# A change to a kernel

A Trainium2 kernel in raw Bass. Each change is traced through the code before it is run; then its result is given, and at the end why.

## The inputs

The reference program's inputs, by name, type and shape:

~~~text
x: float32 [32, 256, 256]
cond_1024: float32 [32, 256]
L0_cond_router_w: float32 [8, 256]
L0_cond_router_t_w: float32 [8, 256]
L0_cond_router_bias: float32 [8]
L0_cond_sw1: float32 [512, 256]
L0_cond_sw3: float32 [512, 256]
L0_cond_sw2: float32 [256, 512]
L0_cond_rw1: float32 [8, 128, 256]
L0_cond_rw2: float32 [8, 256, 128]
L1_cond_Wx: float32 [256, 256]
L1_cond_Wh: float32 [256, 256]
L1_cond_b: float32 [256]
~~~

## The kernel

This version passes the check below.

~~~python
from contextlib import ExitStack
import concourse.bass as bass
from concourse import mybir
F32 = mybir.dt.float32
F32R = mybir.dt.float32r
BF16 = mybir.dt.bfloat16
F16 = mybir.dt.float16
ALU = mybir.AluOpType
ACT = mybir.ActivationFunctionType
AX = mybir.AxisListType
P = 128
BATCH, TIME, DIM = 32, 256, 256
EXPERTS = 8
HIDDEN_SHARED = 512
STEPS = 16
TOK = STEPS * BATCH
CHUNKS = TIME // STEPS
KT = DIM // P
SHARED = HIDDEN_SHARED // P
BLOCKS = SHARED + EXPERTS
TILES = 2 * SHARED + EXPERTS
LAG = 4
EPS = 1e-9
H_SCALE = 2.0 ** 12
W_SCALE = 2.0 ** 13
PRODUCTS = [[0, 1], [0]]
EXPONENT = 0x7F800000
BIAS_ROWS = 96
RING = [0, 1, 2] * 5 + [1]
W1, W3, W2, R1, R2, WX = 0, 1024, 2048, 3072, 5120, 7168
W_COLS = 7680
GROUP = 1024
GROUPS = [(a, min(a + GROUP, W_COLS)) for a in range(0, W_COLS, GROUP)]
WH, COND, RW, RT, RB, RANK = 0, 512, 576, 592, 608, 616
S_COLS = 624
DOWN = {0: [(10, (0, 1), 1)], 1: [(11, (0, 1), 1)],
        4: [(0, (0,), 0)], 5: [(0, (1,), 0)], 6: [(1, (0,), 0)], 7: [(1, (1,), 0)],
        8: [(2, (0, 1), 0)], 9: [(3, (0, 1), 0)],
        **{10 + e: [(4 + e, (0, 1), 0)] for e in range(6)}}
ROUTER_OPS = 27
SCALE_OPS, WH_OPS, B_OPS = 5, 5, 11
LOGIT_OPS = 3
def moe_rnn(nc, x_in, w_in, s_in, b_in, scratch, out):
    with ExitStack() as ctx:
        def sb(name, shape, dt=F32):
            return ctx.enter_context(nc.sbuf_tensor(name, shape, dt))
        def pb(name, shape):
            return ctx.enter_context(nc.psum_tensor(name, shape, F32))
        def sem(name):
            return ctx.enter_context(nc.semaphore(name))
        w_raw = sb("w_raw", [P, W_COLS - 4 * GROUP])
        w_hi = sb("w_hi", [P, W_COLS], F32R)
        w_lo = sb("w_lo", [P, W_COLS], F32R)
        small = sb("small", [P, S_COLS])
        x = [sb(f"x{p}", [P, KT, TOK]) for p in range(2)]
        x_hi = [sb(f"x_hi{p}", [P, KT, TOK], F32R) for p in range(2)]
        x_lo = [sb(f"x_lo{p}", [P, KT, TOK], F32R) for p in range(2)]
        x1 = [sb(f"x1_{p}", [P, KT, TOK]) for p in range(2)]
        x1_hi = sb("x1_hi", [P, KT, TOK], F32R)
        x1_lo = sb("x1_lo", [P, KT, TOK], F32R)
        h = [sb(f"h{p}", [P, KT, TOK]) for p in range(2)]
        h_part = [[sb(f"h_part{n}_{s}", [P, KT, BATCH], F16) for s in range(2)] for n in range(2)]
        wh_part = [sb(f"wh_part{n}", [P, KT * DIM], F16) for n in range(2)]
        row_max = sb("row_max", [P, 1])
        wh_max = sb("wh_max", [P, 1])
        wh_inv = sb("wh_inv", [P, 1])
        x_factor = sb("x_factor", [P, 1])
        tanh_scale = sb("tanh_scale", [P, 1])
        wh_rest = sb("wh_rest", [P, KT * DIM])
        b_raw = sb("b_raw", [BIAS_ROWS, DIM])
        b_part = [sb(f"b_part{n}", [BIAS_ROWS, DIM], BF16) for n in range(3)]
        b_rows = sb("b_rows", [BIAS_ROWS, DIM], BF16)
        ones = sb("ones", [BIAS_ROWS, TOK], BF16)
        gate_bc = [sb(f"gate_bc{p}", [P, EXPERTS, TOK]) for p in range(2)]
        g = [sb(f"g{i}", [P, TOK]) for i in range(2)]
        u = sb("u", [P, TOK])
        hs = [sb(f"hs{i}", [P, TOK]) for i in range(2)]
        hs_hi = [sb(f"hs_hi{i}", [P, TOK], F32R) for i in range(3)]
        hs_lo = [sb(f"hs_lo{i}", [P, TOK], F32R) for i in range(3)]
        rw_pad = sb("rw_pad", [P, KT, P], F32R)
        t_bias = sb("t_bias", [BATCH, EXPERTS])
        route_t = sb("route_t", [BATCH, STEPS, 32])
        logit = sb("logit", [BATCH, STEPS, EXPERTS])
        score = sb("score", [BATCH, STEPS, EXPERTS])
        sel = sb("sel", [BATCH, STEPS, EXPERTS])
        hit = sb("hit", [BATCH, STEPS, EXPERTS])
        first = sb("first", [BATCH, STEPS, EXPERTS])
        second = sb("second", [BATCH, STEPS, EXPERTS])
        top = sb("top", [BATCH, STEPS])
        den = sb("den", [BATCH, STEPS])
        inv = sb("inv", [BATCH, STEPS])
        big = sb("big", [BATCH, STEPS])
        comb = sb("comb", [BATCH, STEPS, 32])
        comb_t = [sb(f"comb_t{p}", [32, TOK]) for p in range(2)]
        gelu_probe = sb("gelu_probe", [BATCH, 1])
        up = [pb(f"up{i}", [P, TOK]) for i in range(3)]
        acc = [pb(f"acc{m}", [P, TOK]) for m in range(KT)]
        rec = pb("rec", [P, KT, TOK])
        route = pb("route", [P, 512])
        small_loaded = sem("small_loaded")
        w_loaded = [sem(f"w_loaded{i}") for i in range(len(GROUPS))]
        x_loaded = [sem(f"x_loaded{p}") for p in range(2)]
        comb_stored = sem("comb_stored")
        gate_loaded = [sem(f"gate_loaded{p}") for p in range(2)]
        out_stored = [sem(f"out_stored{p}") for p in range(2)]
        w_hi_done = sem("w_hi_done")
        w_lo_done = sem("w_lo_done")
        w_rest_done = sem("w_rest_done")
        rw_cleared = sem("rw_cleared")
        rw_hi_done = sem("rw_hi_done")
        rw_lo_done = sem("rw_lo_done")
        comb_cleared = sem("comb_cleared")
        x_hi_done = sem("x_hi_done")
        x_lo_done = sem("x_lo_done")
        t_bias_done = sem("t_bias_done")
        t_bias_copied = sem("t_bias_copied")
        route_done = sem("route_done")
        score_done = sem("score_done")
        router_step = sem("router_step")
        up_done = sem("up_done")
        down_done = sem("down_done")
        act_done = sem("act_done")
        u_done = sem("u_done")
        hs_done = sem("hs_done")
        hi_done = sem("hi_done")
        lo_done = sem("lo_done")
        x1_done = sem("x1_done")
        x1_hi_done = sem("x1_hi_done")
        x1_lo_done = sem("x1_lo_done")
        wx_done = sem("wx_done")
        rec_done = sem("rec_done")
        h_done = sem("h_done")
        part_done = [sem(f"part{n}_done") for n in range(2)]
        b_loaded = sem("b_loaded")
        row_max_done = sem("row_max_done")
        wh_max_done = sem("wh_max_done")
        scale_step = sem("scale_step")
        wx_scaled = sem("wx_scaled")
        wh_step = sem("wh_step")
        b_step = sem("b_step")
        out_done = sem("out_done")
        block = ctx.enter_context(nc.Block())
        def schedule(eng, prologue, body):
            prologue()
            body(0, 0, new=True, one=False, two=False, nxt=True)
            body(1, 1, new=True, one=True, two=False, nxt=True)
            body(2, 0, new=True, one=True, two=True, nxt=True)
            with eng.Fori(1, CHUNKS // 2 - 1) as pair:
                body(pair * 2 + 1, 1, new=True, one=True, two=True, nxt=True)
                body(pair * 2 + 2, 0, new=True, one=True, two=True, nxt=True)
            body(CHUNKS - 1, 1, new=True, one=True, two=True, nxt=False)
            body(CHUNKS, 0, new=False, one=True, two=True, nxt=False)
            body(CHUNKS + 1, 1, new=False, one=False, two=True, nxt=False)
        def steps_of(c, i, one, two):
            if known(c, CHUNKS - 1):
                if i < LAG:
                    return [(2, STEPS - LAG + i)]
                if i < 8:
                    return [(1, i - LAG)]
                r = i - LAG + (i - 7) // 2
                return [(1, r)] if i % 2 else [(1, r), (1, r + 1)]
            if i < LAG:
                return [(2, STEPS - LAG + i)] if two and not known(c, CHUNKS) else []
            return [(1, i - LAG)] if one else []
        def raw(n):
            a, b = GROUPS[n]
            if R1 <= a < WX:
                return gate_bc[1][:, :, :].rearrange("p e n -> p (e n)")[:, a - R1:b - R1]
            return w_raw[:, a:b] if a < R1 else w_raw[:, a - 4 * GROUP:b - 4 * GROUP]
        def known(c, n):
            return isinstance(c, int) and c == n
        def below(c, n):
            return isinstance(c, int) and c < n
        def nth(c, par):
            return c * 8 + (16 - 8 * par)
        @block.sync
        def _(sp):
            def load_x(c, par):
                sp.dma_start(x[par][:, :, :], x_in[bass.ts(c, P), :].rearrange("p (k n) -> p k n", k=KT)
                             ).then_inc(x_loaded[par], 16)
            def load_w(n):
                a, b = GROUPS[n]
                sp.dma_start(raw(n), w_in[:, a:b]).then_inc(w_loaded[n], 16)
            def gates(c, par):
                sp.wait_ge(router_step, c * ROUTER_OPS + ROUTER_OPS)
                if not below(c, 2):
                    sp.wait_ge(gate_loaded[par], nth(c - 2, par))
                rows = scratch[par * EXPERTS:(par + 1) * EXPERTS, :]
                sp.dma_start(rows, comb_t[par][0:EXPERTS, :]).then_inc(comb_stored, 16)
                sp.wait_ge(comb_stored, c * 16 + 16)
                if not below(c, 2):
                    sp.wait_ge(hs_done, c * BLOCKS - BLOCKS)
                if known(c, 1):
                    sp.wait_ge(w_rest_done, 5)
                flat = rows.rearrange("(o e) n -> o (e n)", o=1)
                sp.dma_start(gate_bc[par][:, :, :].rearrange("p e n -> p (e n)"),
                             flat.broadcast_to([P, EXPERTS * TOK])).then_inc(gate_loaded[par], 16)
            def prologue():
                load_x(0, 0)
                load_w(0)
                load_w(1)
                load_x(1, 1)
                for n in range(2, len(GROUPS)):
                    load_w(n)
            def body(c, par, new, one, two, nxt):
                if known(c, 0):
                    gates(0, 0)
                if nxt and not known(c, 0):
                    sp.wait_ge(x1_done, c * KT)
                    load_x(c + 1, 1 - par)
                if two:
                    sp.wait_ge(out_done, c - 1)
                    sp.dma_start(out[bass.ts(c - 2, P), :].rearrange("p (k n) -> p k n", k=KT),
                                 x1[par][:, :, :]).then_inc(out_stored[par], 16)
                if nxt:
                    gates(c + 1, 1 - par)
            schedule(sp, prologue, body)
            for par in range(2):
                sp.wait_ge(out_stored[par], 16 * (CHUNKS // 2))
        @block.tensor
        def _(pe):
            def three(dst, col, hi, lo, start, stop, inc=None):
                wh, wl = w_hi[:, col:col + P], w_lo[:, col:col + P]
                pe.matmul(dst, wh, hi, start=start, stop=False, skip_group_check=True)
                pe.matmul(dst, wh, lo, start=False, stop=False, skip_group_check=True)
                mm = pe.matmul(dst, wl, hi, start=False, stop=stop, skip_group_check=True)
                if inc is not None:
                    mm.then_inc(inc, 1)
            def router(c, par):
                if known(c, 0):
                    pe.wait_ge(rw_lo_done, 1)
                    pe.wait_ge(t_bias_copied, 1)
                else:
                    pe.wait_ge(router_step, c * ROUTER_OPS + (1 - ROUTER_OPS))
                pe.wait_ge(x_lo_done, c + 1)
                for k in range(KT):
                    for part in (x_hi, x_lo):
                        mm = pe.matmul(route[:, :], rw_pad[:, k, :], part[par][:, k, :],
                                       start=(k == 0 and part is x_hi),
                                       stop=(k == KT - 1 and part is x_lo))
                mm.then_inc(route_done, 1)
            def recur(q, r):
                cols = slice(r * BATCH, (r + 1) * BATCH)
                if known(q, 0) and r == 0:
                    pe.wait_ge(wh_step, 1)
                    for m in range(KT):
                        for k in range(KT):
                            mm = pe.matmul(rec[:, m, cols],
                                           small[:, WH + k * DIM + m * P:WH + k * DIM + (m + 1) * P],
                                           small[:, COND + k * BATCH:COND + (k + 1) * BATCH],
                                           start=False, stop=(k == KT - 1), skip_group_check=True)
                    mm.then_inc(rec_done, 1)
                    return
                if known(q, 0) and r == 1:
                    pe.wait_ge(wh_step, WH_OPS)
                for n in range(2):
                    pe.wait_ge(part_done[n], q * STEPS + r)
                    for m in range(KT):
                        for k in range(KT):
                            for w in PRODUCTS[n]:
                                mm = pe.matmul(rec[:, m, cols],
                                               wh_part[w][:, k * DIM + m * P:k * DIM + (m + 1) * P],
                                               h_part[n][(r - 1) % 2][:, k, :], start=False,
                                               stop=(n == 1 and k == KT - 1 and w == PRODUCTS[1][-1]),
                                               skip_group_check=True)
                mm.then_inc(rec_done, 1)
            def input_part(q):
                if known(q, 0):
                    pe.wait_ge(b_step, B_OPS)
                else:
                    pe.wait_ge(h_done, q * STEPS)
                for m in range(KT):
                    pe.matmul(rec[:, m, :], b_rows[:, m * P:(m + 1) * P], ones[:, :],
                              start=True, stop=False, skip_group_check=True)
                for k in range(KT):
                    pe.wait_ge(x1_lo_done, q * KT + (k + 1))
                    for m in range(KT):
                        last = k == KT - 1 and m == KT - 1
                        three(rec[:, m, :], WX + k * DIM + m * P, x1_hi[:, k, :], x1_lo[:, k, :],
                              False, False, wx_done if last else None)
            def up_waits(c, i):
                back, prev = 0, i - 1
                while RING[prev % TILES] != RING[i]:
                    prev -= 1
                if prev < 0:
                    back, prev = 1, prev + TILES
                if not (known(c, 0) and back):
                    if prev >= 2 * SHARED:
                        pe.wait_ge(act_done, c * BLOCKS + (prev - SHARED + 1 - back * BLOCKS))
                    elif prev % 2:
                        pe.wait_ge(hs_done, c * BLOCKS + (prev // 2 + 1 - back * BLOCKS))
                    else:
                        pe.wait_ge(u_done, c * SHARED + (prev // 2 + 1 - back * SHARED))
                if i == 0:
                    pe.wait_ge(x_lo_done, c + 1)
                if known(c, 0):
                    if i < 2:
                        pe.wait_ge(w_lo_done, i + 1)
                    if i in (8, 12):
                        pe.wait_ge(w_rest_done, i // 4)
            def up_tile(c, i, par, ks):
                if ks[0] == 0:
                    up_waits(c, i)
                for k in ks:
                    if i < 2 * SHARED:
                        col = (W3 if i % 2 else W1) + k * HIDDEN_SHARED + (i // 2) * P
                    else:
                        col = R1 + (i - 2 * SHARED) * DIM + k * P
                    three(up[RING[i]][:, :], col, x_hi[par][:, k, :], x_lo[par][:, k, :],
                          k == 0, k == KT - 1, up_done if k == KT - 1 else None)
            def down(c, b, ms):
                if ms[0] == 0:
                    pe.wait_ge(lo_done, c * BLOCKS + (b + 1))
                    if b == 0 and not known(c, 0):
                        pe.wait_ge(x1_done, c * KT)
                    if known(c, 0) and b in (0, 4, 8):
                        pe.wait_ge(w_rest_done, {0: 1, 4: 4, 8: 5}[b])
                for m in ms:
                    col = (W2 + b * DIM if b < SHARED else R2 + (b - SHARED) * DIM) + m * P
                    three(acc[m][:, :], col, hs_hi[b % 3][:, :], hs_lo[b % 3][:, :],
                          b == 0, b == BLOCKS - 1, down_done if m == KT - 1 else None)
            def prologue():
                pe.wait_ge(small_loaded, 16)
                for k in range(KT):
                    mm = pe.matmul(route[0:BATCH, 0:EXPERTS],
                                   small[:, COND + k * BATCH:COND + (k + 1) * BATCH],
                                   small[:, RT + k * EXPERTS:RT + (k + 1) * EXPERTS],
                                   start=(k == 0), stop=(k == KT - 1))
                mm.then_inc(t_bias_done, 1)
                router(0, 0)
            def body(c, par, new, one, two, nxt):
                for i in range(STEPS):
                    steps = steps_of(c, i, one, two)
                    for back, r in steps[:1]:
                        recur(c - back, r)
                    if new and i == 3:
                        up_tile(c, 3, par, (1,))
                    elif new:
                        up_tile(c, i, par, (0, 1))
                    if new and i == 2:
                        up_tile(c, 3, par, (0,))
                    for back, r in steps[1:]:
                        recur(c - back, r)
                    if i == LAG + 2 and nxt:
                        router(c + 1, 1 - par)
                    for b, ms, back in DOWN.get(i, []):
                        if back and one:
                            down(c - 1, b, ms)
                        if not back and new:
                            down(c, b, ms)
                    if i == LAG - 1 and one:
                        if known(c, 1):
                            pe.wait_ge(w_rest_done, 6)
                        input_part(c - 1)
            schedule(pe, prologue, body)
        @block.scalar
        def _(act):
            def split_w(n):
                a, b = GROUPS[n]
                act.wait_ge(w_loaded[n], 16)
                if n == len(GROUPS) - 1:
                    act.wait_ge(wx_scaled, 1)
                act.copy(w_hi[:, a:b], raw(n)).then_inc(w_hi_done, 1)
            def split_x(c, par):
                act.wait_ge(x_loaded[par], nth(c, par))
                if not below(c, 2):
                    act.wait_ge(up_done, c * TILES - TILES)
                act.copy(x_hi[par][:, :, :], x[par][:, :, :]).then_inc(x_hi_done, 1)
            def squash(c, b):
                tile = 2 * b if b < SHARED else b + SHARED
                act.wait_ge(up_done, c * TILES + (tile + 1))
                if not (known(c, 0) and b < 2):
                    act.wait_ge(hs_done, c * BLOCKS + (b - 1))
                if b < SHARED:
                    ins = act.activation(g[b % 2][:, :], up[RING[tile]][:, :], ACT.Tanh, scale=0.5)
                else:
                    ins = act.activation(g[b % 2][:, :], up[RING[tile]][:, :], ACT.Gelu)
                ins.then_inc(act_done, 1)
            def high(c, b):
                act.wait_ge(hs_done, c * BLOCKS + (b + 1))
                if not (known(c, 0) and b < 3):
                    act.wait_ge(down_done, c * BLOCKS + (b - 2))
                act.copy(hs_hi[b % 3][:, :], hs[b % 2][:, :]).then_inc(hi_done, 1)
            def recur(q, r, par):
                if r == 0 and not below(q, 2):
                    act.wait_ge(out_done, q - 1)
                act.wait_ge(rec_done, q * STEPS + (r + 1))
                if known(q, 0) and r == 0:
                    act.wait_ge(scale_step, SCALE_OPS)
                cols = slice(r * BATCH, (r + 1) * BATCH)
                act.activation(h[par][:, :, cols], rec[:, :, cols], ACT.Tanh, scale=tanh_scale[:, :]
                               ).then_inc(h_done, 1)
            def sigmoid(c):
                act.wait_ge(router_step, c * ROUTER_OPS + LOGIT_OPS)
                act.activation(score[:, :, :], logit[:, :, :], ACT.Sigmoid).then_inc(score_done, 1)
            def load_gelu(c):
                act.wait_ge(score_done, c + 1)
                act.activation(gelu_probe[:, :], score[:, 0, 0:1], ACT.Gelu)
            def prologue():
                act.dma_start(small[:, :], s_in[:, :]).then_inc(small_loaded, 16)
                act.dma_start(b_raw[:, :], b_in.broadcast_to([BIAS_ROWS, DIM])).then_inc(b_loaded, 16)
                act.wait_ge(rw_cleared, 1)
                act.wait_ge(small_loaded, 16)
                act.copy(rw_pad[:, :, 0:EXPERTS],
                         small[:, RW:RW + KT * EXPERTS].rearrange("p (k e) -> p k e", k=KT)
                         ).then_inc(rw_hi_done, 1)
                split_x(0, 0)
                split_w(0)
                split_w(1)
                sigmoid(0)
            def body(c, par, new, one, two, nxt):
                for i in range(STEPS):
                    if i == 0 and one:
                        squash(c - 1, BLOCKS - 1)
                    if new and i in (1, 3, 5, 7):
                        squash(c, i // 2)
                    if new and i > 8:
                        squash(c, SHARED + i - 9)
                    steps = steps_of(c, i, one, two)
                    for back, r in steps[:1]:
                        recur(c - back, r, par if back == 2 else 1 - par)
                    if i == 0 and one:
                        high(c - 1, BLOCKS - 1)
                    if i == 2 and one:
                        for k in range(KT):
                            act.wait_ge(x1_done, c * KT - KT + (k + 1))
                            if not known(c, 1):
                                act.wait_ge(wx_done, c - 1)
                            act.copy(x1_hi[:, k, :], x1[1 - par][:, k, :]).then_inc(x1_hi_done, 1)
                    if new and i in (3, 4, 6, 8):
                        high(c, {3: 0, 4: 1, 6: 2, 8: 3}[i])
                    if new and i > 8:
                        high(c, SHARED + i - 9)
                    for back, r in steps[1:]:
                        recur(c - back, r, par if back == 2 else 1 - par)
                    if i == 4 and nxt:
                        split_x(c + 1, 1 - par)
                    if known(c, 0):
                        if i in (0, 2, 3, 5, 6, 14):
                            split_w({0: 2, 2: 3, 3: 4, 5: 5, 6: 6, 14: 7}[i])
                    if i == 7 and nxt:
                        sigmoid(c + 1)
                    if i == 8 and nxt:
                        load_gelu(c + 1)
            schedule(act, prologue, body)
        @block.gpsimd
        def _(pool):
            pool.memset(rw_pad[:, :, :].bitcast(F32), 0.0).then_inc(rw_cleared, 1)
            pool.memset(comb[:, :, :], 0.0).then_inc(comb_cleared, 1)
            pool.memset(b_rows[:, :], 0.0).then_inc(b_step, 1)
            pool.memset(ones[:, :], 1.0).then_inc(b_step, 1)
            def low_w(n):
                a, b = GROUPS[n]
                pool.wait_ge(w_hi_done, n + 1)
                pool.tensor_tensor(w_lo[:, a:b], raw(n), w_hi[:, a:b].bitcast(F32), ALU.subtract
                                   ).then_inc(w_rest_done, 1)
            low_w(2)
            pool.wait_ge(row_max_done, 1)
            nc.gpsimd.partition_all_reduce(wh_max[:, :], row_max[:, :], P, bass.bass_isa.ReduceOp.max
                                           ).then_inc(wh_max_done, 1)
            for n in range(3, len(GROUPS) - 1):
                low_w(n)
            pool.wait_ge(scale_step, SCALE_OPS)
            pool.wait_ge(w_loaded[-1], 16)
            pool.tensor_scalar(raw(len(GROUPS) - 1), raw(len(GROUPS) - 1), x_factor[:, :], None, ALU.mult
                               ).then_inc(wx_scaled, 1)
            wh = small[:, WH:WH + KT * DIM]
            pool.tensor_scalar(wh, wh, x_factor[:, :], None, ALU.mult).then_inc(wh_step, 1)
            pool.wait_ge(b_loaded, 16)
            pool.tensor_scalar(b_raw[:, :], b_raw[:, :], x_factor[0:BIAS_ROWS, :], None, ALU.mult
                               ).then_inc(b_step, 1)
            pool.wait_ge(wh_step, 1)
            pool.tensor_scalar(wh_rest[:, :], wh, 1.0 / H_SCALE, None, ALU.mult).then_inc(wh_step, 1)
            pool.wait_ge(wh_step, 2)
            pool.tensor_copy(wh_part[0][:, :], wh_rest[:, :]).then_inc(wh_step, 1)
            pool.wait_ge(wh_step, 3)
            pool.tensor_tensor(wh_rest[:, :], wh_rest[:, :], wh_part[0][:, :], ALU.subtract
                               ).then_inc(wh_step, 1)
            pool.wait_ge(wh_step, 4)
            pool.tensor_copy(wh_part[1][:, :], wh_rest[:, :]).then_inc(wh_step, 1)
            for n in range(3):
                pool.wait_ge(b_step, 3 + 2 * n)
                pool.tensor_copy(b_part[n][:, :], b_raw[:, :]).then_inc(b_step, 1)
                if n < 2:
                    pool.wait_ge(b_step, 4 + 2 * n)
                    pool.tensor_tensor(b_raw[:, :], b_raw[:, :], b_part[n][:, :], ALU.subtract
                                       ).then_inc(b_step, 1)
            pool.wait_ge(b_step, 8)
            for n in range(3):
                if n:
                    pool.wait_ge(b_step, 8 + n)
                pool.tensor_copy(b_rows[32 * n:32 * n + 1, :], b_part[n][32 * n:32 * n + 1, :]
                                 ).then_inc(b_step, 1)
            pool.wait_ge(b_step, B_OPS)
            low_w(len(GROUPS) - 1)
        @block.vector
        def _(dve):
            def low_w(n):
                a, b = GROUPS[n]
                dve.wait_ge(w_hi_done, n + 1)
                dve.tensor_tensor(w_lo[:, a:b], raw(n), w_hi[:, a:b].bitcast(F32), ALU.subtract
                                  ).then_inc(w_lo_done, 1)
            def low_x(c, par):
                dve.wait_ge(x_hi_done, c + 1)
                dve.tensor_tensor(x_lo[par][:, :, :], x[par][:, :, :], x_hi[par][:, :, :].bitcast(F32),
                                  ALU.subtract).then_inc(x_lo_done, 1)
            def half_silu(c, j):
                dve.wait_ge(act_done, c * BLOCKS + (j + 1))
                if j:
                    dve.wait_ge(hs_done, c * BLOCKS + j)
                dve.scalar_tensor_tensor(out=u[:, :], in0=g[j % 2][:, :], scalar=1.0,
                                         in1=up[RING[2 * j]][:, :], op0=ALU.add, op1=ALU.mult
                                         ).then_inc(u_done, 1)
            def shared_product(c, j):
                dve.wait_ge(u_done, c * SHARED + (j + 1))
                dve.wait_ge(up_done, c * TILES + (2 * j + 2))
                dve.scalar_tensor_tensor(out=hs[j % 2][:, :], in0=u[:, :], scalar=0.5,
                                         in1=up[RING[2 * j + 1]][:, :], op0=ALU.mult, op1=ALU.mult
                                         ).then_inc(hs_done, 1)
            def routed_product(c, e, par):
                b = SHARED + e
                if e == 0:
                    dve.wait_ge(gate_loaded[par], nth(c, par))
                dve.wait_ge(act_done, c * BLOCKS + (b + 1))
                dve.tensor_tensor(hs[b % 2][:, :], g[b % 2][:, :], gate_bc[par][:, e, :], ALU.mult
                                  ).then_inc(hs_done, 1)
            def low(c, b):
                dve.wait_ge(hi_done, c * BLOCKS + (b + 1))
                dve.tensor_tensor(hs_lo[b % 3][:, :], hs[b % 2][:, :], hs_hi[b % 3][:, :].bitcast(F32),
                                  ALU.subtract).then_inc(lo_done, 1)
            def each(a):
                return a.rearrange("p (t o) -> p t o", o=1).broadcast_to([BATCH, STEPS, EXPERTS])
            def per_expert(a):
                return a.rearrange("p (o e) -> p o e", o=1).broadcast_to([BATCH, STEPS, EXPERTS])
            def logits(c):
                base = c * ROUTER_OPS
                dve.wait_ge(route_done, c + 1)
                if known(c, 0):
                    dve.wait_ge(t_bias_copied, 1)
                dve.transpose(route_t[:, :, :].rearrange("p s r -> p (s r)"), route[0:32, :]
                              ).then_inc(router_step, 1)
                dve.wait_ge(router_step, base + 1)
                dve.tensor_tensor(logit[:, :, :], route_t[:, :, 0:EXPERTS],
                                  route_t[:, :, EXPERTS:2 * EXPERTS], ALU.add).then_inc(router_step, 1)
                dve.wait_ge(router_step, base + 2)
                dve.tensor_tensor(logit[:, :, :], logit[:, :, :], per_expert(t_bias[:, :]), ALU.add
                                  ).then_inc(router_step, 1)
            def selection(c):
                dve.wait_ge(score_done, c + 1)
                dve.tensor_tensor(sel[:, :, :], score[:, :, :],
                                  per_expert(small[0:BATCH, RB:RB + EXPERTS]), ALU.add
                                  ).then_inc(router_step, 1)
            def reach(c, n):
                base = c * ROUTER_OPS + n
                dve.wait_ge(router_step, base)
                dve.tensor_reduce(top[:, :], sel[:, :, :], AX.X, ALU.max).then_inc(router_step, 1)
                dve.wait_ge(router_step, base + 1)
                dve.tensor_tensor(hit[:, :, :], sel[:, :, :], each(top[:, :]), ALU.is_equal
                                  ).then_inc(router_step, 1)
                dve.wait_ge(router_step, base + 2)
                dve.tensor_tensor(hit[:, :, :], hit[:, :, :],
                                  per_expert(small[0:BATCH, RANK:RANK + EXPERTS]), ALU.mult
                                  ).then_inc(router_step, 1)
            def lowest(c, n, one):
                base = c * ROUTER_OPS + n
                dve.wait_ge(router_step, base)
                dve.tensor_reduce(top[:, :], hit[:, :, :], AX.X, ALU.max).then_inc(router_step, 1)
                dve.wait_ge(router_step, base + 1)
                dve.tensor_tensor(one[:, :, :], hit[:, :, :], each(top[:, :]), ALU.is_equal
                                  ).then_inc(router_step, 1)
            def strike_first(c):
                dve.wait_ge(router_step, c * ROUTER_OPS + 9)
                dve.scalar_tensor_tensor(out=sel[:, :, :], in0=first[:, :, :], scalar=-3.0e38,
                                         in1=sel[:, :, :], op0=ALU.mult, op1=ALU.add
                                         ).then_inc(router_step, 1)
            def picked_sum(c):
                base = c * ROUTER_OPS
                dve.wait_ge(router_step, base + 15)
                dve.tensor_tensor(second[:, :, :], first[:, :, :], second[:, :, :], ALU.add
                                  ).then_inc(router_step, 1)
                dve.wait_ge(router_step, base + 16)
                if known(c, 0):
                    dve.wait_ge(comb_cleared, 1)
                dve.tensor_tensor(comb[:, :, 0:EXPERTS], second[:, :, :], score[:, :, :], ALU.mult
                                  ).then_inc(router_step, 1)
                dve.wait_ge(router_step, base + 17)
                dve.tensor_reduce(den[:, :], comb[:, :, 0:EXPERTS], AX.X, ALU.add
                                  ).then_inc(router_step, 1)
                dve.wait_ge(router_step, base + 18)
                dve.tensor_scalar(inv[:, :], den[:, :], EPS, None, ALU.add).then_inc(router_step, 1)
                dve.tensor_scalar(big[:, :], den[:, :], EPS, None, ALU.is_gt).then_inc(router_step, 1)
            def factors(c):
                base = c * ROUTER_OPS
                dve.wait_ge(router_step, base + 19)
                dve.reciprocal(inv[:, :], inv[:, :]).then_inc(router_step, 1)
                dve.wait_ge(router_step, base + 21)
                dve.tensor_tensor(inv[:, :], inv[:, :], big[:, :], ALU.mult).then_inc(router_step, 1)
                dve.tensor_scalar(big[:, :], big[:, :], -0.5, 0.5, ALU.mult, ALU.add
                                  ).then_inc(router_step, 1)
            def combine(c, par):
                base = c * ROUTER_OPS
                dve.wait_ge(router_step, base + 23)
                dve.tensor_tensor(comb[:, :, 0:EXPERTS], comb[:, :, 0:EXPERTS], each(inv[:, :]), ALU.mult
                                  ).then_inc(router_step, 1)
                dve.tensor_tensor(second[:, :, :], second[:, :, :], each(big[:, :]), ALU.mult
                                  ).then_inc(router_step, 1)
                dve.wait_ge(router_step, base + 25)
                dve.tensor_tensor(comb[:, :, 0:EXPERTS], comb[:, :, 0:EXPERTS], second[:, :, :], ALU.add
                                  ).then_inc(router_step, 1)
                dve.wait_ge(router_step, base + 26)
                if not below(c, 2):
                    dve.wait_ge(comb_stored, c * 16 - 16)
                dve.transpose(comb_t[par][:, :], comb[:, :, :].rearrange("p t e -> p (t e)")
                              ).then_inc(router_step, 1)
            def routing(c, par, piece):
                if piece == 0:
                    selection(c)
                    reach(c, 4)
                if piece == 1:
                    lowest(c, 7, first)
                    strike_first(c)
                if piece == 2:
                    reach(c, 10)
                if piece == 3:
                    lowest(c, 13, second)
                if piece == 4:
                    picked_sum(c)
                if piece == 5:
                    factors(c)
                if piece == 6:
                    combine(c, par)
            def residual(c, par, m):
                if m == 0:
                    dve.wait_ge(down_done, c * BLOCKS + BLOCKS)
                    if not below(c, 2):
                        dve.wait_ge(out_stored[par], nth(c - 2, par))
                dve.scalar_tensor_tensor(out=x1[par][:, m, :], in0=acc[m][:, :], scalar=1.0 / 3.0,
                                         in1=x[par][:, m, :], op0=ALU.mult, op1=ALU.add
                                         ).then_inc(x1_done, 1)
            def low_x1(c, par, k):
                dve.wait_ge(x1_hi_done, c * KT + (k + 1))
                dve.tensor_tensor(x1_lo[:, k, :], x1[par][:, k, :], x1_hi[:, k, :].bitcast(F32),
                                  ALU.subtract).then_inc(x1_lo_done, 1)
            def output(c, par):
                dve.wait_ge(h_done, c * STEPS + STEPS)
                dve.tensor_tensor(x1[par][:, :, :], x1[par][:, :, :], h[par][:, :, :], ALU.add
                                  ).then_inc(out_done, 1)
            def split_h(q, r, par):
                if not (known(q, CHUNKS - 1) and r == STEPS - 1):
                    cols = slice(r * BATCH, (r + 1) * BATCH)
                    parts = [h_part[n][r % 2][:, :, :] for n in range(2)]
                    dve.wait_ge(h_done, q * STEPS + (r + 1))
                    dve.tensor_scalar(parts[0], h[par][:, :, cols], H_SCALE, None, ALU.mult
                                      ).then_inc(part_done[0], 1)
                    dve.wait_ge(part_done[0], q * STEPS + (r + 1))
                    dve.scalar_tensor_tensor(out=parts[1], in0=h[par][:, :, cols], scalar=H_SCALE,
                                             in1=parts[0], op0=ALU.mult, op1=ALU.subtract
                                             ).then_inc(part_done[1], 1)
            def factors_of_wh():
                i32 = mybir.dt.int32
                dve.wait_ge(wh_max_done, 1)
                dve.tensor_scalar(wh_max[:, :], wh_max[:, :], 2.0 ** -30, 2.0 ** 90, ALU.max, ALU.min
                                  ).then_inc(scale_step, 1)
                dve.wait_ge(scale_step, 1)
                dve.tensor_scalar(wh_max[:, :].bitcast(i32), wh_max[:, :].bitcast(i32), EXPONENT, None,
                                  ALU.bitwise_and).then_inc(scale_step, 1)
                dve.wait_ge(scale_step, 2)
                dve.tensor_scalar(wh_inv[:, :].bitcast(i32), wh_max[:, :].bitcast(i32), -1.0,
                                  float(254 << 23), ALU.mult, ALU.add).then_inc(scale_step, 1)
                dve.tensor_scalar(tanh_scale[:, :], wh_max[:, :], 1.0 / (H_SCALE * W_SCALE), None,
                                  ALU.mult).then_inc(scale_step, 1)
                dve.wait_ge(scale_step, 3)
                dve.tensor_scalar(x_factor[:, :], wh_inv[:, :], H_SCALE * W_SCALE, None, ALU.mult
                                  ).then_inc(scale_step, 1)
            def prologue():
                dve.wait_ge(t_bias_done, 1)
                dve.tensor_copy(t_bias[:, :], route[0:BATCH, 0:EXPERTS]).then_inc(t_bias_copied, 1)
                dve.wait_ge(rw_hi_done, 1)
                dve.tensor_tensor(rw_pad[:, :, EXPERTS:2 * EXPERTS],
                                  small[:, RW:RW + KT * EXPERTS].rearrange("p (k e) -> p k e", k=KT),
                                  rw_pad[:, :, 0:EXPERTS].bitcast(F32), ALU.subtract
                                  ).then_inc(rw_lo_done, 1)
                low_x(0, 0)
                low_w(0)
                logits(0)
                low_w(1)
                routing(0, 0, 0)
                dve.tensor_reduce(row_max[:, :], small[:, WH:WH + KT * DIM], AX.X, ALU.max,
                                  apply_absolute_value=True).then_inc(row_max_done, 1)
            def body(c, par, new, one, two, nxt):
                for i in range(STEPS):
                    steps = steps_of(c, i, one, two)
                    if i == 0 and one:
                        routed_product(c - 1, EXPERTS - 1, 1 - par)
                    if i == 2 and one:
                        residual(c - 1, 1 - par, 0)
                    if i > 8 and new:
                        routed_product(c, i - 9, par)
                    for back, r in steps[:1]:
                        split_h(c - back, r, par if back == 2 else 1 - par)
                    if i == 0 and one:
                        low(c - 1, BLOCKS - 1)
                    if i == 2 and one:
                        residual(c - 1, 1 - par, 1)
                        low_x1(c - 1, 1 - par, 0)
                        low_x1(c - 1, 1 - par, 1)
                    if i in (2, 4, 6, 8) and new:
                        shared_product(c, i // 2 - 1)
                    if i in (1, 3, 5, 7) and new:
                        half_silu(c, i // 2)
                    if i in (3, 4, 6, 8) and new:
                        low(c, {3: 0, 4: 1, 6: 2, 8: 3}[i])
                    if i > 8 and new:
                        low(c, SHARED + i - 9)
                    for back, r in steps[1:]:
                        split_h(c - back, r, par if back == 2 else 1 - par)
                    if i == 3 and two:
                        output(c - 2, par)
                    if i == 4 and nxt:
                        low_x(c + 1, 1 - par)
                    if known(c, 0):
                        for piece in {1: (1,), 2: (2, 3), 3: (4,), 4: (5, 6)}.get(i, ()):
                            routing(0, 0, piece)
                        if i == 8:
                            factors_of_wh()
                    if i == 6 and nxt:
                        logits(c + 1)
                    if i >= 8 and i < 15 and nxt:
                        routing(c + 1, 1 - par, i - 8)
            schedule(dve, prologue, body)
def kernel(x, cond_1024, L0_cond_router_w, L0_cond_router_t_w, L0_cond_router_bias, L0_cond_sw1,
           L0_cond_sw3, L0_cond_sw2, L0_cond_rw1, L0_cond_rw2, L1_cond_Wx, L1_cond_Wh, L1_cond_b):
    import numpy as np
    import concourse.bacc as bacc
    from concourse.bass_utils import run_bass_kernel_spmd
    def rows(a):
        a = np.asarray(a).reshape(KT, P, -1)
        return a.transpose(1, 0, 2).reshape(P, -1)
    def cols(a):
        return rows(np.asarray(a).T)
    x_np = np.asarray(x).reshape(BATCH, CHUNKS, STEPS, KT, P).transpose(1, 4, 3, 2, 0)
    x_np = np.ascontiguousarray(x_np).reshape(CHUNKS * P, KT * TOK)
    sw2, rw1, rw2 = np.asarray(L0_cond_sw2), np.asarray(L0_cond_rw1), np.asarray(L0_cond_rw2)
    w_np = np.concatenate([
        cols(L0_cond_sw1), cols(L0_cond_sw3),
        sw2.T.reshape(SHARED, P, DIM).transpose(1, 0, 2).reshape(P, -1),
        rw1.reshape(EXPERTS, P, KT, P).transpose(3, 0, 2, 1).reshape(P, -1),
        rw2.transpose(2, 0, 1).reshape(P, -1),
        rows(L1_cond_Wx)], axis=1)
    bias = np.broadcast_to(np.asarray(L0_cond_router_bias)[None, :], (P, EXPERTS))
    rank = np.broadcast_to(np.arange(EXPERTS, 0, -1, dtype=np.float32)[None, :], (P, EXPERTS))
    s_np = np.concatenate([rows(L1_cond_Wh), cols(cond_1024), cols(L0_cond_router_w), cols(L0_cond_router_t_w),
                           bias, rank], axis=1)
    nc = bacc.Bacc("TRN2", target_bir_lowering=False, num_devices=1)
    arrays = {"x_in": x_np, "w_in": np.ascontiguousarray(w_np), "s_in": np.ascontiguousarray(s_np),
              "b_in": np.asarray(L1_cond_b).reshape(1, DIM)}
    ins = [nc.dram_tensor(n, a.shape, F32, kind="ExternalInput").ap() for n, a in arrays.items()]
    scratch = nc.dram_tensor("scratch", (2 * EXPERTS, TOK), F32, kind="Internal").ap()
    out = nc.dram_tensor("out", (CHUNKS * P, KT * TOK), F32, kind="ExternalOutput").ap()
    moe_rnn(nc, *ins, scratch, out)
    got = run_bass_kernel_spmd(nc, [arrays], core_ids=[0]).results[0]["out"]
    got = got.reshape(CHUNKS, P, KT, STEPS, BATCH).transpose(4, 0, 3, 2, 1)
    return np.ascontiguousarray(got).reshape(BATCH, TIME, DIM)
~~~

## The check

Each version is built for the chip and then run in the instruction-level simulator with its race detector on. The run must end, and the outputs must be finite and agree with the reference within bounds. A version can fail by a data race, a semaphore race, a deadlock, NaN or inf, wrong values, a read of memory that it has not written, or a refusal by the build. The simulator fills memory that was never written with NaN and refuses most reads of bytes that still belong to an earlier tile.

## Change 1, to the kernel above

~~~diff
--- before.py
+++ after.py
@@ -38,6 +38,7 @@
         8: [(2, (0, 1), 0)], 9: [(3, (0, 1), 0)],
         **{10 + e: [(4 + e, (0, 1), 0)] for e in range(6)}}
 ROUTER_OPS = 27
+FIRST_GATES = 2
 SCALE_OPS, WH_OPS, B_OPS = 5, 5, 11
 LOGIT_OPS = 3
 def moe_rnn(nc, x_in, w_in, s_in, b_in, scratch, out):
@@ -61,6 +62,7 @@
         h = [sb(f"h{p}", [P, KT, TOK]) for p in range(2)]
         h_part = [[sb(f"h_part{n}_{s}", [P, KT, BATCH], F16) for s in range(2)] for n in range(2)]
         wh_part = [sb(f"wh_part{n}", [P, KT * DIM], F16) for n in range(2)]
+        zero = sb("zero", [P, 1])
         row_max = sb("row_max", [P, 1])
         wh_max = sb("wh_max", [P, 1])
         wh_inv = sb("wh_inv", [P, 1])
@@ -102,6 +104,7 @@
         x_loaded = [sem(f"x_loaded{p}") for p in range(2)]
         comb_stored = sem("comb_stored")
         gate_loaded = [sem(f"gate_loaded{p}") for p in range(2)]
+        first_gates_loaded = sem("first_gates_loaded")
         out_stored = [sem(f"out_stored{p}") for p in range(2)]
         w_hi_done = sem("w_hi_done")
         w_lo_done = sem("w_lo_done")
@@ -109,6 +112,7 @@
         rw_cleared = sem("rw_cleared")
         rw_hi_done = sem("rw_hi_done")
         rw_lo_done = sem("rw_lo_done")
+        zero_set = sem("zero_set")
         comb_cleared = sem("comb_cleared")
         x_hi_done = sem("x_hi_done")
         x_lo_done = sem("x_lo_done")
@@ -193,8 +197,13 @@
                 if known(c, 1):
                     sp.wait_ge(w_rest_done, 5)
                 flat = rows.rearrange("(o e) n -> o (e n)", o=1)
-                sp.dma_start(gate_bc[par][:, :, :].rearrange("p e n -> p (e n)"),
-                             flat.broadcast_to([P, EXPERTS * TOK])).then_inc(gate_loaded[par], 16)
+                into = gate_bc[par][:, :, :].rearrange("p e n -> p (e n)")
+                early = FIRST_GATES * TOK if known(c, 0) else 0
+                if early:
+                    sp.dma_start(into[:, 0:early], flat[:, 0:early].broadcast_to([P, early])
+                                 ).then_inc(first_gates_loaded, 16)
+                sp.dma_start(into[:, early:], flat[:, early:].broadcast_to([P, EXPERTS * TOK - early])
+                             ).then_inc(gate_loaded[par], 16)
             def prologue():
                 load_x(0, 0)
                 load_w(0)
@@ -363,8 +372,6 @@
                 act.copy(w_hi[:, a:b], raw(n)).then_inc(w_hi_done, 1)
             def split_x(c, par):
                 act.wait_ge(x_loaded[par], nth(c, par))
-                if not below(c, 2):
-                    act.wait_ge(up_done, c * TILES - TILES)
                 act.copy(x_hi[par][:, :, :], x[par][:, :, :]).then_inc(x_hi_done, 1)
             def squash(c, b):
                 tile = 2 * b if b < SHARED else b + SHARED
@@ -400,6 +407,7 @@
                 act.dma_start(small[:, :], s_in[:, :]).then_inc(small_loaded, 16)
                 act.dma_start(b_raw[:, :], b_in.broadcast_to([BIAS_ROWS, DIM])).then_inc(b_loaded, 16)
                 act.wait_ge(rw_cleared, 1)
+                act.activation(gelu_probe[:, :], rw_pad[0:BATCH, 0, 0:1].bitcast(F32), ACT.Gelu)
                 act.wait_ge(small_loaded, 16)
                 act.copy(rw_pad[:, :, 0:EXPERTS],
                          small[:, RW:RW + KT * EXPERTS].rearrange("p (k e) -> p k e", k=KT)
@@ -433,8 +441,8 @@
                         high(c, SHARED + i - 9)
                     for back, r in steps[1:]:
                         recur(c - back, r, par if back == 2 else 1 - par)
-                    if i == 4 and nxt:
-                        split_x(c + 1, 1 - par)
+                    if i == 4 and known(c, 0):
+                        split_x(1, 1)
                     if known(c, 0):
                         if i in (0, 2, 3, 5, 6, 14):
                             split_w({0: 2, 2: 3, 3: 4, 5: 5, 6: 6, 14: 7}[i])
@@ -447,6 +455,7 @@
         def _(pool):
             pool.memset(rw_pad[:, :, :].bitcast(F32), 0.0).then_inc(rw_cleared, 1)
             pool.memset(comb[:, :, :], 0.0).then_inc(comb_cleared, 1)
+            pool.memset(zero[:, :], 0.0).then_inc(zero_set, 1)
             pool.memset(b_rows[:, :], 0.0).then_inc(b_step, 1)
             pool.memset(ones[:, :], 1.0).then_inc(b_step, 1)
             def low_w(n):
@@ -454,45 +463,60 @@
                 pool.wait_ge(w_hi_done, n + 1)
                 pool.tensor_tensor(w_lo[:, a:b], raw(n), w_hi[:, a:b].bitcast(F32), ALU.subtract
                                    ).then_inc(w_rest_done, 1)
-            low_w(2)
-            pool.wait_ge(row_max_done, 1)
-            nc.gpsimd.partition_all_reduce(wh_max[:, :], row_max[:, :], P, bass.bass_isa.ReduceOp.max
-                                           ).then_inc(wh_max_done, 1)
-            for n in range(3, len(GROUPS) - 1):
-                low_w(n)
-            pool.wait_ge(scale_step, SCALE_OPS)
-            pool.wait_ge(w_loaded[-1], 16)
-            pool.tensor_scalar(raw(len(GROUPS) - 1), raw(len(GROUPS) - 1), x_factor[:, :], None, ALU.mult
-                               ).then_inc(wx_scaled, 1)
-            wh = small[:, WH:WH + KT * DIM]
-            pool.tensor_scalar(wh, wh, x_factor[:, :], None, ALU.mult).then_inc(wh_step, 1)
-            pool.wait_ge(b_loaded, 16)
-            pool.tensor_scalar(b_raw[:, :], b_raw[:, :], x_factor[0:BIAS_ROWS, :], None, ALU.mult
-                               ).then_inc(b_step, 1)
-            pool.wait_ge(wh_step, 1)
-            pool.tensor_scalar(wh_rest[:, :], wh, 1.0 / H_SCALE, None, ALU.mult).then_inc(wh_step, 1)
-            pool.wait_ge(wh_step, 2)
-            pool.tensor_copy(wh_part[0][:, :], wh_rest[:, :]).then_inc(wh_step, 1)
-            pool.wait_ge(wh_step, 3)
-            pool.tensor_tensor(wh_rest[:, :], wh_rest[:, :], wh_part[0][:, :], ALU.subtract
-                               ).then_inc(wh_step, 1)
-            pool.wait_ge(wh_step, 4)
-            pool.tensor_copy(wh_part[1][:, :], wh_rest[:, :]).then_inc(wh_step, 1)
-            for n in range(3):
-                pool.wait_ge(b_step, 3 + 2 * n)
-                pool.tensor_copy(b_part[n][:, :], b_raw[:, :]).then_inc(b_step, 1)
-                if n < 2:
-                    pool.wait_ge(b_step, 4 + 2 * n)
-                    pool.tensor_tensor(b_raw[:, :], b_raw[:, :], b_part[n][:, :], ALU.subtract
-                                       ).then_inc(b_step, 1)
-            pool.wait_ge(b_step, 8)
-            for n in range(3):
-                if n:
-                    pool.wait_ge(b_step, 8 + n)
-                pool.tensor_copy(b_rows[32 * n:32 * n + 1, :], b_part[n][32 * n:32 * n + 1, :]
-                                 ).then_inc(b_step, 1)
-            pool.wait_ge(b_step, B_OPS)
-            low_w(len(GROUPS) - 1)
+            zeros = zero[:, :].rearrange("p (k n) -> p k n", k=1).broadcast_to([P, KT, TOK])
+            def split_x(c, par):
+                pool.wait_ge(x_loaded[par], nth(c, par))
+                pool.wait_ge(up_done, c * TILES - TILES)
+                pool.tensor_tensor(x_hi[par][:, :, :], x[par][:, :, :], zeros, ALU.add
+                                   ).then_inc(x_hi_done, 1)
+                pool.wait_ge(x_hi_done, c + 1)
+                pool.tensor_tensor(x_lo[par][:, :, :], x[par][:, :, :], x_hi[par][:, :, :].bitcast(F32),
+                                   ALU.subtract).then_inc(x_lo_done, 1)
+            def prologue():
+                pool.wait_ge(zero_set, 1)
+                low_w(2)
+                pool.wait_ge(row_max_done, 1)
+                nc.gpsimd.partition_all_reduce(wh_max[:, :], row_max[:, :], P, bass.bass_isa.ReduceOp.max
+                                               ).then_inc(wh_max_done, 1)
+                for n in range(3, len(GROUPS) - 1):
+                    low_w(n)
+                pool.wait_ge(scale_step, SCALE_OPS)
+                pool.wait_ge(w_loaded[-1], 16)
+                pool.tensor_scalar(raw(len(GROUPS) - 1), raw(len(GROUPS) - 1), x_factor[:, :], None, ALU.mult
+                                   ).then_inc(wx_scaled, 1)
+                wh = small[:, WH:WH + KT * DIM]
+                pool.tensor_scalar(wh, wh, x_factor[:, :], None, ALU.mult).then_inc(wh_step, 1)
+                pool.wait_ge(b_loaded, 16)
+                pool.tensor_scalar(b_raw[:, :], b_raw[:, :], x_factor[0:BIAS_ROWS, :], None, ALU.mult
+                                   ).then_inc(b_step, 1)
+                pool.wait_ge(wh_step, 1)
+                pool.tensor_scalar(wh_rest[:, :], wh, 1.0 / H_SCALE, None, ALU.mult).then_inc(wh_step, 1)
+                pool.wait_ge(wh_step, 2)
+                pool.tensor_copy(wh_part[0][:, :], wh_rest[:, :]).then_inc(wh_step, 1)
+                pool.wait_ge(wh_step, 3)
+                pool.tensor_tensor(wh_rest[:, :], wh_rest[:, :], wh_part[0][:, :], ALU.subtract
+                                   ).then_inc(wh_step, 1)
+                pool.wait_ge(wh_step, 4)
+                pool.tensor_copy(wh_part[1][:, :], wh_rest[:, :]).then_inc(wh_step, 1)
+                for n in range(3):
+                    pool.wait_ge(b_step, 3 + 2 * n)
+                    pool.tensor_copy(b_part[n][:, :], b_raw[:, :]).then_inc(b_step, 1)
+                    if n < 2:
+                        pool.wait_ge(b_step, 4 + 2 * n)
+                        pool.tensor_tensor(b_raw[:, :], b_raw[:, :], b_part[n][:, :], ALU.subtract
+                                           ).then_inc(b_step, 1)
+                pool.wait_ge(b_step, 8)
+                for n in range(3):
+                    if n:
+                        pool.wait_ge(b_step, 8 + n)
+                    pool.tensor_copy(b_rows[32 * n:32 * n + 1, :], b_part[n][32 * n:32 * n + 1, :]
+                                     ).then_inc(b_step, 1)
+                pool.wait_ge(b_step, B_OPS)
+                low_w(len(GROUPS) - 1)
+            def body(c, par, new, one, two, nxt):
+                if nxt and not known(c, 0):
+                    split_x(c + 1, 1 - par)
+            schedule(pool, prologue, body)
         @block.vector
         def _(dve):
             def low_w(n):
@@ -519,7 +543,9 @@
                                          ).then_inc(hs_done, 1)
             def routed_product(c, e, par):
                 b = SHARED + e
-                if e == 0:
+                if known(c, 0) and e == 0:
+                    dve.wait_ge(first_gates_loaded, 16)
+                if e == (FIRST_GATES if known(c, 0) else 0):
                     dve.wait_ge(gate_loaded[par], nth(c, par))
                 dve.wait_ge(act_done, c * BLOCKS + (b + 1))
                 dve.tensor_tensor(hs[b % 2][:, :], g[b % 2][:, :], gate_bc[par][:, e, :], ALU.mult
@@ -716,8 +742,8 @@
                         split_h(c - back, r, par if back == 2 else 1 - par)
                     if i == 3 and two:
                         output(c - 2, par)
-                    if i == 4 and nxt:
-                        low_x(c + 1, 1 - par)
+                    if i == 4 and known(c, 0):
+                        low_x(1, 1)
                     if known(c, 0):
                         for piece in {1: (1,), 2: (2, 3), 3: (4,), 4: (5, 6)}.get(i, ()):
                             routing(0, 0, piece)
~~~

### Trace

1. The diff, hunk by hunk.
 - `FIRST_GATES = 2`: a new constant.
 - `zero`, [128,1] fp32, in SBUF.
 - Semaphores `first_gates_loaded` and `zero_set`.
 - `gates`: for chunk 0 the broadcast into `gate_bc[0]` becomes two DMAs, columns 0:1024 and 1024:4096.
 - ACT `split_x`: the `up_done` wait is gone, and the call is made only for chunks 0 and 1.
 - ACT prologue: a Gelu from `rw_pad` into `gelu_probe`.
 - Pool: memset of `zero`, a new `split_x` that writes `x_hi` and `x_lo`, the old straight code moved into `prologue`, a `body`, and `schedule(pool, ...)`.
 - DVE: `routed_product` waits change, and `low_x` is called only for chunks 0 and 1.

2. Space. In bytes per partition: w_raw 14336, w_hi and w_lo 61440, small 2496, x/x_hi/x_lo/x1 32768, x1_hi/x1_lo 8192, h 8192, halves and wh_rest 4608, bias buffers and ones 4096, gate_bc 32768, g/u/hs 10240, hs_hi/hs_lo 12288, rw_pad 1024, router buffers with comb_t about 11550, and scalars. The total is about 204,000, against about 212,992 usable. `zero` adds 4 bytes before padding, so it fits.

3. Gate DMAs. For c = 0, `early` is 1024; the destination slices [128,1024] and [128,3072] match their sources. For every other c, including loop expressions, `known` is false and `early` is 0, so the old single DMA results. Both transfers follow `sp.wait_ge(comb_stored, 16)`, so the scratch rows have landed.

4. Does DVE read gates before they land? In chunk 0, e=0 waits `first_gates_loaded` 16, covering experts 0 and 1. At e=2 it waits `gate_loaded[0]` at nth(0,0)=16, covering experts 2 to 7. Chunk 1 waits at e=0 for nth(1,1)=8+8=16, and chunk 2 for 32. Each full 16 means that DMA landed.

5. Can `gates(2,0)` overwrite scratch rows 0 and 1 while the early DMA still reads them? Its direct wait, `gate_loaded[0]` 16, is on the semaphore that the second DMA raises. But SP first waits `router_step` 81. DVE produces 81 in body 1, after passing `wait_ge(first_gates_loaded, 16)` at i=9 of body 0. That orders the read before the rewrite. The rewrite of `gate_bc[0]` also waits `hs_done` 12.

6. Gelu in the ACT prologue. It reads `rw_pad[0:32, 0, 0:1]` after `rw_cleared` 1, so the bytes are zeros, written by Pool. The next ACT instruction on `rw_pad` overwrites columns 0:8. This is a read followed by a write on one strict FIFO queue, with the `small_loaded` wait between. DVE's write is to columns 8:16. `load_gelu(1)` rewrites `gelu_probe` only after `score_done` 2, from a later ACT instruction.

7. Legality of the Pool operands. `zero` viewed as [128,1,1] broadcasts to [128,2,512] with zero steps. Everything is in SBUF, both inputs fp32, output fp32r. Pool's `low_w` already writes fp32r from `tensor_tensor`. Does adding zero round as the ACT copy did? The add is fp32 arithmetic written out at the output type, and `x_lo` is computed from the stored `x_hi`. The Trainium skill does not state Pool's fp32r rounding, so a small numerical doubt remains. The Pool prologue opens with `wait_ge(zero_set, 1)`, which closes the memset.

8. Pool `split_x`, first trip: body(1,1) calls `split_x(2, 0)`. Body 0 is excluded by `not known(c, 0)`, and ACT and DVE do chunk 1. Pool waits `x_loaded[0]` at nth(2,0)=32, the second load of x0. Then comes `up_done` 16, all tiles of chunk 0. PE's `router(0)` precedes those tiles in order, so both reads of `x_hi[0]` and `x_lo[0]` are finished. `x_hi_done` becomes 3, Pool waits 3, then `x_lo_done` becomes 3.
 Middle: chunk 5, par 1, waits `x_loaded[1]` 40+8=48, its third load, and `up_done` 64, the tiles of chunks 0 to 3.
 Last: body(14,0) makes chunk 15, with x_loaded 120+8=128, the eighth load, and `up_done` 224. Body 15 has `nxt=False`. Loop pairs 1 to 6 give bodies 3 to 14, so chunks 4 to 15 are each split once.

9. Two producers on `x_hi_done` and `x_lo_done`: can Pool's third increment come before the second from ACT or DVE? Pool waits `up_done` 16. PE issues tile 15 at i=15 of body 0, after `router(1, 1)` at i=6, which waits `x_lo_done` 2. DVE gives that only after `x_hi_done` 2. So both second increments, and the DVE wait for `x_hi_done` 2, precede Pool's third.

10. Which waits left with the removed calls? ACT lost `x_loaded` and `up_done`; its `squash` waits on larger `up_done` values, and its `x1_hi` copy waits on `x1_done`. DVE lost `x_hi_done`; `residual(c)` reads `x[par]` after `down_done`. That follows PE's up tiles, hence PE's `x_lo_done` c+1, hence Pool's `x_loaded` wait. So the load is ordered before the residual.

11. Can SP reload `x[0]` while Pool still reads it? `load_x(4, 0)` in body 3 waits `x1_done` 6, so `residual(2)` is done; that needs PE's tiles of chunk 2, which need `x_lo_done` 3, Pool's completed subtract. The add completed before it through the `x_hi_done` wait. The same chain keeps the next `x_loaded[0]` increment after Pool's wait for 32.

12. Deadlock. Pool now does its prologue first. That ends with `low_w(7)`, needing `w_hi_done` 8 from ACT at i=14 of body 0, which needs `wx_scaled`, issued earlier by Pool. `scale_step` 5 comes from DVE at i=8 of body 0. None of these waits on chunk 2. In body 1, Pool needs x0's reload, which needs `x1_done` 2 from DVE at i=2, which needs `down_done` 12 from PE at i=0 and 1. PE's `router(2)` is at i=6, later. `input_part(0)` at i=3 needs `w_rest_done` 6 and `b_step` 11, both in Pool's prologue ahead of `split_x(2)`. No cycle appears.

13. Moved Pool code. The order of `low_w`, the reduction, the scaling and the bias steps is unchanged. `b_step` still reaches 2 from the memsets, 3 from scaling, 8 after the three parts, and 11 at the end. `wh_step` still reaches 5.

14. Weighing. No fault was found. The riskiest new access is Pool's write of `x_hi` over PE's reads, closed by `pool.wait_ge(up_done, c * TILES - TILES)`. The shared semaphores are ordered through `router(1, 1)`. What remains is the rounding of Pool's add to fp32r and builder details. The forecast is that this version passes.

Verdict before the run: it passes the check (chance of passing: 86 in 100).

### Result

The version failed with a data race.

~~~text
RaceCondition: Single-core race (core 0)
WRITE(rw_pad) without proper synchronization with prior op READ(rw_pad) which is Activation instruction #3, but this WRITE is only synchronized with Activation instructions through #0.
Prior Instruction I-3061 : ACT Activation wait:S[rw_cleared]>=1 out=[dt.float32@gelu_probe_set:[[1, 32], [1, 1]]] in=[dt.float32@rw_pad_set:[[256, 32], [1, 1]], 0, 1, 0] func=ActivationFunctionType.Gelu 
Current Instruction I-3063 : ACT TensorCopy wait:S[small_loaded]>=16 out=[dt.float32r@rw_pad_set:[[256, 128], [128, 2], [1, 8]]] in=[dt.float32@small_set+576:[[624, 128], [1, 16]]]  update:S[rw_hi_done]++1
~~~

## Trying a fix

The message names two Activation instructions on rw_pad. The prior one, #3, is the new Gelu, which reads rw_pad[0:BATCH, 0, 0:1]. The current one is the act.copy that writes columns 0:8. Its wait is small_loaded>=1 DMA of 16, and rw_cleared>=1 comes from Pool; neither follows the Gelu, which increments nothing. The copy is therefore ordered after Activation instructions only through #0. Queue order starts the copy after the Gelu but does not show that its read has completed. The added act.activation line set this off. A repair can either signal that read's completion or give the Gelu a source that nobody rewrites. The change already has one: zero, written once by Pool and announced by zero_set. Reading it removes the overlap without a new semaphore. The later gelu_probe write waits for score_done from a later Activation instruction.

~~~diff
--- before.py
+++ after.py
@@ -408,5 +408,6 @@
                 act.dma_start(b_raw[:, :], b_in.broadcast_to([BIAS_ROWS, DIM])).then_inc(b_loaded, 16)
                 act.wait_ge(rw_cleared, 1)
-                act.activation(gelu_probe[:, :], rw_pad[0:BATCH, 0, 0:1].bitcast(F32), ACT.Gelu)
+                act.wait_ge(zero_set, 1)
+                act.activation(gelu_probe[:, :], zero[0:BATCH, :], ACT.Gelu)
                 act.wait_ge(small_loaded, 16)
                 act.copy(rw_pad[:, :, 0:EXPERTS],
~~~

The Gelu no longer touches rw_pad, and zero has no write after its memset, so the reported pair is gone. Pool raises zero_set once, before any wait of its own, so the new wait neither deadlocks nor meets a later increment. rw_cleared still orders the copy after the clearing. The remaining risk lies in what the early stop hid: Pool's split_x, its rounding to fp32r, and the shared counts of x_hi_done and x_lo_done, which trace back cleanly. Chance of passing: 88 in 100.

The patched version passed the check.

The run confirms that the patched version passes the check; it was not run on a chip. The patch cures the fault, since no instruction writes `zero` after its memset. The Gelu, and the copy behind it, now also wait for Pool's memset of `zero`. No other place needs mending. The cause gives the copy's wait as "small_loaded>=1 DMA of 16"; the message and code say `small_loaded` at least 16.

## Why change 1 failed

The deciding rule is the one in the message: for these two Activation instructions, the earlier read must be covered by a synchronization that reaches it, and issue order does not count. Before the change no Activation instruction read `rw_pad` ahead of the copy, so `act.wait_ge(rw_cleared, 1)` was enough.

Whether a chip would be harmed is not settled and not run. The Trainium skill, in its VectorE page, measures stale same-engine reads after writes; the pair here is a write after a read.

The trace in hindsight. Step 6 reached the exact pair and closed it wrongly: "This is a read followed by a write on one strict FIFO queue, with the `small_loaded` wait between." It took queue order as completion order, and took a wait on an unrelated DMA as an ordering. The DMA that raises `small_loaded` is issued ahead of the Gelu, so its count cannot report the Gelu's completion to the copy. Step 14's "No fault was found" rests on that closing and falls with it.

The same step's closing of the `gelu_probe` rewrite holds, for the reason it gave: `act.wait_ge(score_done, c + 1)` waits on an increment that a later Activation instruction makes.

The recounted totals of step 2 and the semaphore values of steps 5 and 8 stand. The patched version keeps the Pool `split_x` and the divided gate DMAs, so its pass agrees with those steps in the simulator.

To carry over. When an added instruction reads a buffer that a later instruction on the same engine overwrites, check that a wait ahead of the overwrite follows, directly or through other engines' waits, an increment made by that reader or by a later compute instruction of its engine, or that an explicit drain of that engine stands between the two; or read a buffer that nobody rewrites. A wait on a semaphore raised by a DMA issued earlier does not order the pair for this checker.
